# A change to a kernel

A Trainium2 kernel in raw Bass. Each change is traced through the code before it is run; then its result is given, and at the end why.

## The inputs

From the reference program:

~~~python
kernel_name = 'mk_xattn_ffn_d1_seqx_r4_12f050'
~~~

The reference program's inputs, by name, type and shape:

~~~text
x: float32 [8, 256, 512]
ctx_2048: float32 [8, 256, 512]
L0_xattn_time_decay: float32 [512]
L0_xattn_time_first: float32 [512]
L0_ffn_gate_kernel: float32 [512, 8]
L0_ffn_wi_0: float32 [8, 512, 512]
L0_ffn_wi_1: float32 [8, 512, 512]
L0_ffn_wo: float32 [8, 512, 512]
~~~

## The kernel

This version passes the check below. Parts that the changes do not touch are left out, as marked.

~~~python
from contextlib import ExitStack
import concourse.bass as bass
from concourse import mybir
P = 128
B, T, C = 8, 256, 512
NTOK = B * T
NT = NTOK // P
NC = C // P
GT = 4
NG = NT // GT
GW = GT * P
EX, M = 8, 512
NK = C // P
EPS = 1e-5
EXP_LN_SET = 6
CT = 5
CAP = CT * P
HW = CAP // 2
JT = NT
OOB = NTOK
OV = max(n * min(JT - CT, JT) if 2 * n <= 4 else (2 * NTOK + n * (P - 1)) // P - CT * n
         for n in range(1, EX + 1) if n <= 2 or (2 * NTOK + n * (P - 1)) // P - CT * n > 0)
F32, F32R = mybir.dt.float32, mybir.dt.float32r
BF16, I32, U32 = mybir.dt.bfloat16, mybir.dt.int32, mybir.dt.uint32
ALU, ACT, AX = mybir.AluOpType, mybir.ActivationFunctionType, mybir.AxisListType
def build(nc, x, ctx, decay, first, gate, wi0, wi1, wo, out):
    weights = [w.rearrange("e (k p) m -> e p k m", p=P) for w in (wi0, wi1, wo)]
    x_in = x.rearrange("b (h p) c -> p (b h) c", p=P)
    v_in = ctx.rearrange("b (h p) c -> p (b h) c", p=P)
    out_rows = out.rearrange("b t c -> (b t) c")
    xn_rows = nc.dram_tensor("xn_rows", [NTOK, C], F32, kind="Internal").ap()
    table = nc.dram_tensor("table", [EX * NTOK, 2], I32, kind="Internal").ap()
    with ExitStack() as keep:
        def sb(name, shape, dt=F32, stack=keep):
            return stack.enter_context(nc.sbuf_tensor(name, shape, dt))
        def sem(name):
            return keep.enter_context(nc.semaphore(name))
# ... lines 38 to 41 left out
        before = sb("before", [P, P], BF16)
# ... lines 43 to 56 left out
        def sa(name, shape, dt=F32):
            return sb(name, shape, dt, phase_a)
        X = sa("X", [P, NT, C])
        K = sa("K", [P, GT, C])
        V = sa("V", [P, GT, C])
        decay_row = sa("decay_row", [P, NC, GW])
        f1 = sa("f1", [P, 2, GW])
        f2 = sa("f2", [P, 4, GW])
        vs = sa("vs", [P, 2, GW])
        g1 = sa("g1", [P, 2, GW])
        g2 = sa("g2", [P, 2, GW])
        st_a = sa("st_a", [P, 2, GW])
        st_b = sa("st_b", [P, 2, GW])
        Y = sa("Y", [P, NC, GW])
        XN = sa("XN", [P, GT, C])
        XNT = sa("XNT", [P, 2, NC, P])
# ... lines 73 to 76 left out
        ve = sa("ve", [P, NT]); r0 = sa("r0", [P, NT]); na = sa("na", [P, NT]); nb = sa("nb", [P, NT])
# ... lines 78 to 80 left out
        td = sa("td", [P, NC]); tf = sa("tf", [P, NC]); etd = sa("etd", [P, NC]); dd = sa("dd", [P, NC])
        ub1 = sa("ub1", [P, NC]); ub2 = sa("ub2", [P, NC])
        gk = sa("gk", [P, NC, EX])
# ... lines 84 to 98 left out
        def sbb(name, shape, dt=F32):
            return sb(name, shape, dt, phase_b)
# ... lines 101 to 113 left out
        def sc(name, shape, dt=F32):
            return sb(name, shape, dt, phase_c)
        o_idx = sc("o_idx", [P, 2], I32)
        o_x = sc("o_x", [P, C]); o_acc = sc("o_acc", [P, C]); o_xt = sc("o_xt", [P, NK, P])
        o_s = sc("o_s", [P, M]); o_h = sc("o_h", [P, M]); o_ht = sc("o_ht", [P, NK, P]); o_r = sc("o_r", [P, C])
        phase_c.close()
        bank = [keep.enter_context(nc.psum_tensor(f"bank{i}", [P, 512], F32)) for i in range(8)]
        logits = bank[6][:, 0:GT * EX].rearrange("p (j e) -> p j e", e=EX)
        ranks = bank[6][:, 64:64 + GT * EX].rearrange("p (j e) -> p j e", e=EX)
        x_first = sem("x_first"); x_rest = sem("x_rest")
        small_loaded = sem("small_loaded")
        v_loaded = sem("v_loaded")
        blank_made = sem("blank_made"); table_blank = sem("table_blank")
        const_made = sem("const_made"); ident_made = sem("ident_made")
        decay_exp = sem("decay_exp"); dve_prologue = sem("dve_prologue")
        ln1 = sem("ln1"); ln1_act = sem("ln1_act"); ln1_stat = sem("ln1_stat"); ln1_sum = sem("ln1_sum")
# ... lines 130 to 132 left out
        f2_made = sem("f2_made")
        vs_made = sem("vs_made")
        b_scanned = sem("b_scanned")
        g1_made = sem("g1_made")
        a_scanned = sem("a_scanned")
        den_made = sem("den_made")
        g2_made = sem("g2_made")
        first_made = sem("first_made")
        num_made = sem("num_made")
        y_made = sem("y_made")
# ... lines 143 to 186 left out
        LN1_STEPS = 4
        ROUTE_STEPS = 21
        def apart(engine):
            engine.sem_inc(waits_ended, 1)
        block = keep.enter_context(nc.Block())
        @block.sync
        def _(sp):
            sp.dma_start(X[:, 0:GT, :], x_in[:, 0:GT, :]).then_inc(x_first, 16)
            sp.dma_start(td[:, :], decay).then_inc(small_loaded, 16)
            sp.dma_start(tf[:, :], first).then_inc(small_loaded, 16)
            sp.dma_start(gk[:, :, :], gate).then_inc(small_loaded, 16)
            sp.dma_start(V[:, :, :], v_in[:, 0:GT, :]).then_inc(v_loaded, 16)
            sp.dma_start(X[:, GT:NT, :], x_in[:, GT:NT, :]).then_inc(x_rest, 16)
            sp.wait_ge(blank_made, 2)
            sp.dma_start(table.rearrange("(p n) w -> p n w", p=P), blank[:, :, :]).then_inc(table_blank, 16)
            for m in range(3):
                sp.dma_start(raw[:, m, :, :], weights[m][0]).then_inc(raw_loaded[m], 16)
            def store(b):
                for j in range(GT):
                    t = b * GT + j
                    sp.wait_ge(x1_made, t + 5)
                    sp.dma_start(out_rows[bass.ds(t * P, P), :], X[:, t, :]).then_inc(x1_stored, 16)
                for j in range(GT):
                    t = b * GT + j
                    sp.wait_ge(xn_made, t + 1)
                    sp.dma_start(xn_rows[bass.ds(t * P, P), :], XN[:, j, :]).then_inc(xn_stored[j], 16)
                for j in range(GT):
                    sp.wait_ge(xn_stored[j], b * 16 + 16)
                sp.sem_inc(xn_free, 1)
            sp.wait_ge(v_turned, NC)
            sp.dma_start(V[:, :, :], v_in[:, GT:2 * GT, :]).then_inc(v_loaded, 16)
            with sp.Fori(1, NG - 1) as s:
                store(s - 1)
                sp.wait_ge(v_turned, (s + 1) * NC)
                sp.dma_start(V[:, :, :], v_in[:, bass.ds((s + 1) * GT, GT), :]).then_inc(v_loaded, 16)
            store(NG - 2)
            store(NG - 1)
            sp.wait_ge(rec_stored, 16 * 2 * GT * (NG + 1))
            sp.dma_start(lists[:, 0:EX * JT, :].rearrange("p (e j) w -> p e (j w)", e=EX),
                         table.rearrange("(e p j) w -> p e (j w)", e=EX, p=P)).then_inc(lists_loaded, 16)
            with sp.Fori(1, EX) as e:
                for m in range(3):
                    sp.wait_ge(wl_made, (e - 1) * 3 * NK + NK * (m + 1))
                    sp.dma_start(raw[:, m, :, :], weights[m][e]).then_inc(raw_loaded[m], 16)
            sp.wait_ge(over_ready, 1)
            over = sp.value_load(tiles_over[0:1, 0:1], min_val=0, max_val=OV)
            with sp.If(over > 0):
                with sp.Fori(0, OV) as k:
                    sp.wait_ge(o_fin, k + 1)
                    e = sp.value_load(over_expert[0:1, bass.ds(k, 1)], min_val=0, max_val=EX - 1)
                    for m in range(3):
                        sp.dma_start(raw[:, m, :, :], weights[m][e]).then_inc(o_w, 16)
        @block.gpsimd
        def _(pool):
# ... lines 241 to 265 left out
            pool.wait_ge(table_blank, 16)
            def store_entries(n):
                for i in n:
                    j, c = i // 2, i % 2
                    pool.indirect_dma_start(table, bass.IndirectOffsetOnAxis(ap=row[:, j, c:c + 1], axis=0),
                                            rec[:, j, c, :], None, bounds_check=last_entry,
                                            oob_is_err=False).then_inc(rec_stored, 16)
            last_entry, last_token = pool.to_reg(EX * NTOK - 1), pool.to_reg(NTOK - 1)
            def first_steps(s, c):
                if c == 0:
                    pool.wait_ge(y_turned, s * GT + 1)
                apart(pool)
                pool.tensor_copy(Y[:, c, 0:GW:T], vs[:, c % 2, 0:GW:T]).then_inc(first_made, 1)
            def group(s, stores):
                for c in range(NC):
                    un = s * NC + c
                    vb, fb, gb = vs[:, c % 2, :], f2[:, c, :], g2[:, c % 2, :]
                    pool.wait_ge(vs_made, un + 3)
                    pool.wait_ge(f2_made, un + 3)
                    pool.wait_ge(y_made, un + 3)
                    pool.tensor_tensor(gb, fb, vb, ALU.mult).then_inc(g2_made, 1)
                    pool.wait_ge(b_scanned, un + 3)
                    fv = fb.rearrange("p (b t) -> p b t", t=T)[:, :, 1:T]
                    sv = st_b[:, c % 2, :].rearrange("p (b t) -> p b t", t=T)[:, :, 1:T]
                    pool.wait_ge(g2_made, un + 1)
                    pool.tensor_tensor(fv, fv, sv, ALU.add).then_inc(den_made, 1)
                    if c == 1:
                        first_steps(s, 0)
                    if c > 0:
                        first_steps(s, c)
                    if stores and c > 0:
                        if c == 1:
                            pool.wait_ge(row_init, 2)
                            pool.wait_ge(rows_made, s)
                            apart(pool)
                        store_entries(range((c - 1) * 2 * GT // (NC - 1), c * 2 * GT // (NC - 1)))
                for i in range(3):
                    pool.wait_ge(wh_made, s * 3 + i + 1)
                    h, l, r = (z.rearrange("p m k n -> p (m k) n")[:, bass.ds(s * 3 + i, 1), :]
                               for z in (wh[0], wl[0], raw))
                    pool.tensor_tensor(l, r, h.bitcast(F32), ALU.subtract).then_inc(wl_made, 1)
            group(0, False)
            with pool.Fori(1, NG) as s:
                group(s, True)
            for g in (NG - 2, NG - 1):
                pool.wait_ge(rows_made, g + 2)
                apart(pool)
                store_entries(range(2 * GT))
            pool.wait_ge(phase_a_done, 3)
            for j in range(GT):
                pool.wait_ge(xn_stored[j], 16 * NG)
            pool.wait_ge(x1_stored, 16 * NT)
            pool.memset(xg[:, :, :], 0.0).then_inc(b_cleared, 1)
            pool.memset(acc[:, :, :], 0.0).then_inc(b_cleared, 1)
# ... lines 320 to 327 left out
            def gather_x(p, i):
                r, j = i // CT, i % CT
                if j == 0:
                    pool.tensor_copy(idx[:, r, :], lists_e[:, p * 2 + r, 0:CT, 0]).then_inc(idx_made, 1)
                    pool.wait_ge(idx_made, p * 2 + r + 1)
                pool.wait_ge(xg_turned, p * 2 * CT + i + 1)
                apart(pool)
                pool.indirect_dma_start(xg[:, i % 2, :], None, xn_rows,
                                        bass.IndirectOffsetOnAxis(ap=idx[:, r, j:j + 1], axis=0),
                                        bounds_check=last_token, oob_is_err=False).then_inc(xg_loaded[i % 2], 16)
# ... lines 338 to 389 left out
        def _(act):
            act.add_instruction(mybir.InstLoadActFuncSet(name=nc.get_next_instruction_name(),
                                                         act_func_set_id=EXP_LN_SET))
            act.wait_ge(small_loaded, 48)
            act.activation(etd[:, :], td[:, :], ACT.Exp).then_inc(decay_exp, 1)
            act.wait_ge(decay_exp, 1)
            act.activation(dd[:, :], etd[:, :], ACT.Exp, scale=-1.0).then_inc(decay_exp, 1)
            def first_inv_sqrt(start, log, v, n):
                act.wait_ge(ln1, n * (LN1_STEPS + 2) + 1)
                act.activation(log, v, ACT.Ln).then_inc(ln1_act, 1)
                act.wait_ge(ln1_act, n * 2 + 1)
                act.activation(start, log, ACT.Exp, scale=-0.5).then_inc(ln1_act, 1)
                act.wait_ge(ln1, (n + 1) * (LN1_STEPS + 2))
            def exponentials(s, c):
                un = s * NC + c
                act.wait_ge(k_turned, un + 1)
                act.wait_ge(b_scanned, un + 1)
                act.activation(f1[:, c % 2, :], bank[c % 2][:, :], ACT.Exp, bias=ub1[:, c:c + 1])
                act.wait_ge(y_made, un + 1)
                act.activation(f2[:, c, :], bank[c % 2][:, :], ACT.Exp, bias=ub2[:, c:c + 1]).then_inc(f2_made, 1)
                act.wait_ge(v_turned, un + 1)
                act.wait_ge(first_made, un + 1)
                act.activation(vs[:, c % 2, :], bank[2 + c % 2][:, :], ACT.Copy).then_inc(vs_made, 1)
            def inverse(s, c):
                un = s * NC + c
                fv = f2[:, c, :].rearrange("p (b t) -> p b t", t=T)[:, :, 1:T]
                act.wait_ge(den_made, un + 3)
                act.activation(fv, fv, ACT.Ln).then_inc(ln_made, 1)
                act.wait_ge(ln_made, un + 1)
                act.activation(fv, fv, ACT.Exp, scale=-1.0).then_inc(rden_made, 1)
            def normalise(g):
                for j in range(GT):
                    t = g * GT + j
                    act.activation(K[:, j, :], X[:, t, :], ACT.Identity, bias=nm1[:, bass.ds(t, 1)],
                                   scale=rs1[:, bass.ds(t, 1)]).then_inc(k_ready, 1)
            def normalised(b):
                act.wait_ge(xn_free, b + 1)
                act.wait_ge(ln2, (b + 1) * (LN1_STEPS + 2))
                for j in range(GT):
                    act.activation(XN[:, j, :], X[:, b * GT + j, :], ACT.Identity, bias=nm2[:, j:j + 1],
                                   scale=rs2[:, j:j + 1]).then_inc(xn_made, 1)
            def turned_norm(b, tiles):
                for j in tiles:
                    t = b * GT + j
                    act.wait_ge(xn_turned, t + 1)
                    act.wait_ge(gated, t + 1)
                    act.activation(XNT[:, j % 2, :, :], bank[4 + j % 2].rearrange("p (k n) -> p k n", n=P),
                                   ACT.Copy).then_inc(xnt_made, 1)
            def group(s, front, back, more):
                b = s - 1
                if front:
                    exponentials(s, 0)
                if back:
                    inverse(b, NC - 1)
                if front:
                    exponentials(s, 1)
                    inverse(s, 0)
                if front:
                    exponentials(s, 2)
                if back:
                    act.wait_ge(ln2, b * (LN1_STEPS + 2) + 1)
                    act.activation(lnv2[:, :], ve2[:, :], ACT.Ln).then_inc(ln2_act, 1)
                    act.wait_ge(ln2_act, b * 2 + 1)
                    act.activation(q0[:, :], lnv2[:, :], ACT.Exp, scale=-0.5).then_inc(ln2_act, 1)
                if front:
                    inverse(s, 1)
                    exponentials(s, 3)
                if not back:
                    first_inv_sqrt(r0[:, GT:NT], lnv[:, GT:NT], ve[:, GT:NT], 1)
                if back:
                    normalised(b)
                    turned_norm(b, (0, 1))
                if front:
                    inverse(s, 2)
                    for i in range(3):
                        if i == 0:
                            for m in range(3):
                                act.wait_ge(raw_loaded[m], 16)
                        act.activation(wh[0].rearrange("p m k n -> p (m k) n")[:, bass.ds(s * 3 + i, 1), :],
                                       raw.rearrange("p m k n -> p (m k) n")[:, bass.ds(s * 3 + i, 1), :],
                                       ACT.Copy).then_inc(wh_made, 1)
                if back:
                    turned_norm(b, (2, 3))
                if more:
                    act.wait_ge(k_turned, (s + 1) * NC)
                    normalise(s + 1)
                if back:
                    act.wait_ge(delta_made, b + 1)
                    act.activation(e2[:, :], dlt[:, :], ACT.Exp).then_inc(e2_made, 1)
            first_inv_sqrt(r0[:, 0:GT], lnv[:, 0:GT], ve[:, 0:GT], 0)
            normalise(0)
            group(0, True, False, True)
            with act.Fori(1, NG - 1) as s:
                group(s, True, True, True)
            group(NG - 1, True, True, False)
            group(NG, False, True, False)
            act.wait_ge(e2_made, NG)
            act.sem_inc(phase_a_done, 1)
            act.wait_ge(phase_a_done, 3)
            act.wait_ge(b_cleared, 2)
            def x_high(p, i):
                r, j, tt = i // CT, i % CT, p * 2 * CT + i
                act.wait_ge(xg_turned, tt + 3)
                act.activation(xth[r][:, :, j * P:(j + 1) * P], bank[6 + i % 2].rearrange("p (k n) -> p k n", n=P),
                               ACT.Copy).then_inc(xh_made, 1)
            def w_high(p, r, n):
                e, m = p * 2 + r, n // NK
                if n == 0:
                    act.wait_ge(out_done, e * CT + 1)
                if n % NK == 0:
                    act.wait_ge(raw_loaded[m], (e + 2) * 16)
                act.activation(wh[1 - r][:, m, n % NK, :], raw[:, m, n % NK, :], ACT.Copy).then_inc(wh_made, 1)
            def h_high(p, r, l):
                hb = (p * 2 + r) * 2 * NK + l
                act.wait_ge(hm_made, hb + 3)
                act.activation(hth[:, l % NK, (l // NK) * HW:(l // NK + 1) * HW], hm[:, l % 2, :],
                               ACT.Copy).then_inc(hh_made, 1)
            def silu(p, r, l):
                hb = (p * 2 + r) * 2 * NK + l
                act.wait_ge(h0_done, hb + 1)
                act.wait_ge(hm_made, hb + 1)
                act.activation(sl[:, l % 2, :], bank[l % 2][:, 0:HW], ACT.Silu).then_inc(silu_made, 1)
# ... lines 512 to 543 left out
        def _(dve):
            def inv_sqrt(v, start, a, b, c, r, sem_, base, n):
                steps = (lambda: dve.tensor_tensor(a, start, start, ALU.mult),
                         lambda: dve.tensor_tensor(b, a, v, ALU.mult),
                         lambda: dve.tensor_scalar(c, b, -0.5, 1.5, ALU.mult, ALU.add),
                         lambda: dve.tensor_tensor(r, c, start, ALU.mult))
                for i in range(len(steps)):
                    steps[i]().then_inc(sem_, 1)
                    dve.wait_ge(sem_, base + i + 1)
            dve.memset(decay_row[:, :, :], 1.0).then_inc(dve_prologue, 1)
            dve.wait_ge(small_loaded, 48)
            dve.tensor_scalar(ub1[:, :], tf[:, :], 0.0, -1.0, ALU.max, ALU.mult)
            dve.tensor_scalar(ub2[:, :], tf[:, :], 0.0, None, ALU.min)
            def ln1_stats(g0, g1_, loaded, n, meanwhile=None):
                t0, t1 = g0 * GT, g1_ * GT
                dve.wait_ge(loaded, 16)
                for t in range(t0, t1):
                    dve.bn_stats(stat1[:, t, :], X[:, t, :]).then_inc(ln1_stat, 1)
            def ln1_sums(t0, t1, n):
                for t in range(t0, t1):
                    dve.wait_ge(ln1_stat, t + 1)
                    apart(dve)
                    ins = dve.bn_aggr(mv1[:, t, :], stat1[:, t, :])
                ins.then_inc(ln1_sum, 1)
                dve.wait_ge(ln1_sum, n + 1)
                dve.tensor_scalar(ve[:, t0:t1], mv1[:, t0:t1, 1], EPS, None, ALU.add).then_inc(ln1, 1)
            def ln1_finish(t0, t1, n):
                w = slice(t0, t1)
                dve.wait_ge(ln1_act, 2 * n + 2)
                dve.wait_ge(ln1, n * (LN1_STEPS + 2) + 1)
                inv_sqrt(ve[:, w], r0[:, w], na[:, w], nb[:, w], ncf[:, w], rs1[:, w], ln1,
                         n * (LN1_STEPS + 2) + 1, NT)
                dve.scalar_tensor_tensor(nm1[:, w], mv1[:, w, 0], -1.0, rs1[:, w], ALU.mult, ALU.mult).then_inc(ln1, 1)
            ln1_stats(0, 1, x_first, 0)
            ln1_sums(0, GT, 0)
            dve.wait_ge(decay_exp, 2)
            dve.wait_ge(dve_prologue, 1)
            for c in range(NC):
                last = dve.tensor_scalar(decay_row[:, c, :], decay_row[:, c, :], dd[:, c:c + 1], None, ALU.mult)
            last.then_inc(dve_prologue, 1)
            ln1_finish(0, GT, 0)
            dve.wait_ge(dve_prologue, 2)
            dve.memset(decay_row[:, :, T:T + 1], 0.0).then_inc(dve_prologue, 1)
            dve.wait_ge(dve_prologue, 3)
            dve.sem_inc(rows_made, 1)
            def finish_y(s, c):
                un = s * NC + c
                yv, nv, rv = (z.rearrange("p (b t) -> p b t", t=T)[:, :, 1:T]
                              for z in (Y[:, c, :], g2[:, c % 2, :], f2[:, c, :]))
                dve.wait_ge(num_made, un + 1)
                dve.wait_ge(rden_made, un + 1)
                if c == 0:
                    dve.wait_ge(y_turned, s * GT + 1)
                dve.tensor_tensor(yv, nv, rv, ALU.mult).then_inc(y_made, 1)
            def scans(s, c):
                un, q = s * NC + c, c % 2
                dve.wait_ge(f2_made, un + 3)
                dve.wait_ge(vs_made, un + 3)
                dve.tensor_tensor(g1[:, q, :], f1[:, q, :], vs[:, q, :], ALU.mult).then_inc(g1_made, 1)
                dve.wait_ge(den_made, un + 1)
                dve.tensor_tensor_scan(st_b[:, q, 1:GW], decay_row[:, c, 0:GW - 1], f1[:, q, 0:GW - 1], 0.0,
                                       ALU.mult, ALU.add).then_inc(b_scanned, 1)
                dve.wait_ge(g1_made, un + 1)
                dve.tensor_tensor_scan(st_a[:, q, 1:GW], decay_row[:, c, 0:GW - 1], g1[:, q, 0:GW - 1], 0.0,
                                       ALU.mult, ALU.add).then_inc(a_scanned, 1)
            def numerator(s, c):
                un, q = s * NC + c, c % 2
                gv, av = (z.rearrange("p (b t) -> p b t", t=T)[:, :, 1:T] for z in (g2[:, q, :], st_a[:, q, :]))
                dve.wait_ge(g2_made, un + 1)
                dve.wait_ge(a_scanned, un + 1)
                dve.tensor_tensor(gv, gv, av, ALU.add).then_inc(num_made, 1)
            def w_low(h, l, r):
                return dve.tensor_tensor(l, r, h.bitcast(F32), ALU.subtract)
            def routing(s):
                n = [0]
                def step(ins):
                    n[0] += 1
                    ins.then_inc(route, 1)
                    dve.wait_ge(route, s * ROUTE_STEPS + n[0])
                dve.wait_ge(gated, s * GT + GT + 2)
                dve.wait_ge(rec_stored, (s + 1) * 16 * 2 * GT)
                step(dve.tensor_copy(lg[:, :, :], logits))
                apart(dve)
                for j in range(GT):
                    ins = dve.max(m8[:, j, :], lg[:, j, :])
                step(ins)
                apart(dve)
                for j in range(GT):
                    ins = dve.max_index(i8[:, j, :], m8[:, j, :], lg[:, j, :])
                step(ins)
                dve.tensor_tensor(dlt[:, :], m8[:, :, 1], m8[:, :, 0], ALU.subtract).then_inc(delta_made, 1)
                step(dve.tensor_copy(idxf[:, :, :], i8[:, :, 0:2]))
                step(dve.tensor_tensor(oh[:, :, :, :],
                                       iota8[:, None, None, :].to_broadcast([P, GT, 2, EX]),
                                       idxf[:, :, :, None].to_broadcast([P, GT, 2, EX]), ALU.is_equal))
                step(dve.tensor_tensor(msk[:, :, :], oh[:, :, 0, :], oh[:, :, 1, :], ALU.add))
                for j in range(GT):
                    ins = dve.tensor_tensor(cum[:, j + 1, :], cum[:, j, :], msk[:, j, :], ALU.add)
                    if j < GT - 1:
                        step(ins)
                ins.then_inc(mask_made, 1)
                step(dve.tensor_scalar(ebs[:, :, :], i8[:, :, 0:2].bitcast(I32), NTOK.bit_length() - 1, None,
                                       ALU.logical_shift_left))
                dve.wait_ge(e2_made, s + 1)
                step(dve.tensor_scalar(e2p[:, :], e2[:, :], 1.0, None, ALU.add))
                step(dve.reciprocal(p1[:, :], e2p[:, :]))
                recf = rec.bitcast(F32)
                step(dve.tensor_copy(recf[:, :, 0, 1], p1[:, :]))
                step(dve.tensor_tensor(recf[:, :, 1, 1], p1[:, :], e2[:, :], ALU.mult))
                for q in range(2):
                    ins = dve.tensor_copy(rec[:, :, q, 0], tok[:, bass.ds(s * GT, GT)])
                step(ins)
                dve.wait_ge(ranked, s + 1)
                step(dve.tensor_tensor(ohr[:, :, :, :], oh[:, :, :, :],
                                       ranks[:, :, None, :].to_broadcast([P, GT, 2, EX]), ALU.mult))
                dve.tensor_copy(cum[:, 0, :], cum[:, GT, :]).then_inc(ranks_read, 1)
                step(dve.tensor_reduce(rk[:, :, :], ohr[:, :, :, :], AX.X, ALU.add))
                step(dve.tensor_copy(rki[:, :, :], rk[:, :, :]))
                step(dve.tensor_scalar(lo7[:, :, :], rki[:, :, :], P - 1, JT.bit_length() - 1,
                                       ALU.bitwise_and, ALU.logical_shift_left))
                step(dve.tensor_scalar(hi4[:, :, :], rki[:, :, :], P.bit_length() - 1, None,
                                       ALU.logical_shift_right))
                step(dve.tensor_tensor(lh[:, :, :], lo7[:, :, :], hi4[:, :, :], ALU.bitwise_or))
                dve.tensor_tensor(row[:, :, :], lh[:, :, :], ebs[:, :, :], ALU.bitwise_or).then_inc(rows_made, 1)
                assert n[0] == ROUTE_STEPS, n[0]
            dve.wait_ge(const_made, 2)
            def residual(b, tiles):
                for j in tiles:
                    t = b * GT + j
                    dve.wait_ge(y_turned, t + 2)
                    dve.tensor_tensor(X[:, t, :], X[:, t, :], bank[4 + j][:, :], ALU.add).then_inc(x1_made, 1)
                    if j % 2:
                        for i in (j - 1, j):
                            dve.wait_ge(x1_made, b * GT + i + 5)
                            apart(dve)
                            dve.bn_stats(stat2[:, i, :], X[:, b * GT + i, :]).then_inc(stat2_made, 1)
            def ln2_sums(b):
                for j in range(GT):
                    dve.wait_ge(stat2_made, b * GT + j + 1)
                    apart(dve)
                    ins = dve.bn_aggr(mv2[:, j, :], stat2[:, j, :])
                ins.then_inc(mv2_made, 1)
                dve.wait_ge(mv2_made, b + 1)
                dve.tensor_scalar(ve2[:, :], mv2[:, :, 1], EPS, None, ALU.add).then_inc(ln2, 1)
            def ln2_finish(b):
                dve.wait_ge(ln2_act, b * 2 + 2)
                dve.wait_ge(ln2, b * (LN1_STEPS + 2) + 1)
                inv_sqrt(ve2[:, :], q0[:, :], qa[:, :], qb[:, :], qc[:, :], rs2[:, :], ln2,
                         b * (LN1_STEPS + 2) + 1, GT)
                dve.scalar_tensor_tensor(nm2[:, :], mv2[:, :, 0], -1.0, rs2[:, :], ALU.mult, ALU.mult).then_inc(ln2, 1)
            def group(s, front, back):
                b = s - 1
                if front:
                    scans(s, 0)
                if back:
                    finish_y(b, NC - 1)
                if front:
                    numerator(s, 0)
                    scans(s, 1)
                if back:
                    residual(b, (0, 1))
                if front:
                    finish_y(s, 0)
                    numerator(s, 1)
                if back:
                    residual(b, (2, 3))
                    ln2_sums(b)
                if not back:
                    ln1_stats(1, NG, x_rest, 1)
                    ln1_sums(GT, NT, 1)
                if front:
                    scans(s, 2)
                    finish_y(s, 1)
                    numerator(s, 2)
                if back:
                    ln2_finish(b)
                if front:
                    scans(s, 3)
                if not back:
                    ln1_finish(GT, NT, 1)
                if front:
                    finish_y(s, 2)
                    numerator(s, 3)
                if back:
                    routing(b)
            group(0, True, False)
            with dve.Fori(1, NG) as s:
                group(s, True, True)
            group(NG, False, True)
            dve.wait_ge(rows_made, NG + 1)
            dve.wait_ge(totals_made, 1)
            dve.tensor_copy(totals[:, :], bank[6][:, 128:128 + EX]).then_inc(over_made, 1)
            dve.wait_ge(over_made, 1)
            dve.sem_inc(phase_a_done, 1)
            dve.wait_ge(phase_a_done, 3)
            dve.wait_ge(b_cleared, 2)
            def x_low(p, i):
                r, j, tt = i // CT, i % CT, p * 2 * CT + i
                dve.wait_ge(xh_made, tt + 1)
                dve.tensor_tensor(xtl[r][:, :, j * P:(j + 1) * P], bank[6 + i % 2].rearrange("p (k n) -> p k n", n=P),
                                  xth[r][:, :, j * P:(j + 1) * P].bitcast(F32), ALU.subtract).then_inc(xl_made, 1)
            def wl_chunk(p, r, n):
                e, m = p * 2 + r, n // NK
                dve.wait_ge(wh_made, (e + 1) * 3 * NK + n + 1)
                w_low(wh[1 - r][:, m, n % NK, :], wl[1 - r][:, m, n % NK, :], raw[:, m, n % NK, :]).then_inc(wl_made, 1)
            def h_low(p, r, l):
                hb = (p * 2 + r) * 2 * NK + l
                w = slice((l // NK) * HW, (l // NK + 1) * HW)
                dve.wait_ge(hh_made, hb + 1)
                dve.tensor_tensor(htl[:, l % NK, w], hm[:, l % 2, :], hth[:, l % NK, w].bitcast(F32),
                                  ALU.subtract).then_inc(hl_made, 1)
            def gated_product(p, r, l):
                hb = (p * 2 + r) * 2 * NK + l
                dve.wait_ge(silu_made, hb + 3)
                dve.wait_ge(h1_done, hb + 1)
                dve.tensor_tensor(hm[:, l % 2, :], bank[2 + l % 2][:, 0:HW], sl[:, l % 2, :],
                                  ALU.mult).then_inc(hm_made, 1)
            listf = lists.bitcast(F32)
            def finish(p, r, j):
                e = p * 2 + r
                tt = e * CT + j
                dve.wait_ge(out_done, tt + 2)
                dve.wait_ge(acc_loaded[j], (e + 1) * 16)
                dve.scalar_tensor_tensor(acc[:, j, :], bank[4 + (r * CT + j) % 2][:, :],
                                         listf[:, e * JT + j, 1:2], acc[:, j, :],
                                         ALU.mult, ALU.add).then_inc(fin_made, 1)
            def expert(p, r, last):
                nxt = [(p, CT + j) if r == 0 else (p + 1, j) for j in range(CT)]
# ... lines 772 to 793 left out
            def step(ins):
                n[0] += 1
                ins.then_inc(over_made, 1)
                dve.wait_ge(over_made, n[0])
# ... lines 798 to 819 left out
            with dve.If(over > 0):
                with dve.Fori(0, OV) as k:
                    dve.wait_ge(o_sm, k + 1)
                    dve.wait_ge(o_h01, k + 1)
                    dve.wait_ge(o_copied, k * 3 + 3)
                    dve.tensor_tensor(o_h[:, :], bank[2][:, :], o_s[:, :], ALU.mult).then_inc(o_hm, 1)
                    dve.wait_ge(o_out, k + 1)
                    dve.wait_ge(o_ain, k * 16 + 16)
                    dve.scalar_tensor_tensor(o_r[:, :], bank[4][:, :], o_idx.bitcast(F32)[:, 1:2], o_acc[:, :],
                                             ALU.mult, ALU.add).then_inc(o_fin, 1)
        @block.tensor
        def _(pe):
            pe.wait_ge(ident_made, 2)
            pe.wait_ge(const_made, 2)
            pe.wait_ge(small_loaded, 48)
            def turn_kv(s, c):
                un = s * NC + c
                ch = slice(c * P, (c + 1) * P)
                if c == 0:
                    pe.wait_ge(k_ready, s * GT + GT)
                pe.wait_ge(f2_made, un + 1)
                for j in range(GT):
                    ins = pe.transpose(bank[c % 2][:, j * P:(j + 1) * P], K[:, j, ch], ident[:, :])
                ins.then_inc(k_turned, 1)
                if c == 0:
                    pe.wait_ge(v_loaded, s * 16 + 16)
                pe.wait_ge(vs_made, un + 1)
                for j in range(GT):
                    ins = pe.transpose(bank[2 + c % 2][:, j * P:(j + 1) * P], V[:, j, ch], ident[:, :])
                ins.then_inc(v_turned, 1)
            def turn_y(b):
                pe.wait_ge(y_made, b * NC + NC + 4)
                pe.wait_ge(first_made, b * NC + NC + 2)
                pe.wait_ge(xnt_made, b * GT + 2)
                pe.wait_ge(ranks_read, b + 1)
                for j in range(GT):
                    pe.wait_ge(x1_made, b * GT + j + 1)
                    for c in range(NC):
                        ins = pe.transpose(bank[4 + j][:, c * P:(c + 1) * P], Y[:, c, j * P:(j + 1) * P],
                                           ident[:, :])
                    ins.then_inc(y_turned, 1)
            def turn_norm(b, j):
                t = b * GT + j
                pe.wait_ge(xn_made, t + 1)
                pe.wait_ge(xnt_made, t + 1)
                pe.wait_ge(x1_made, b * GT + GT + 4)
                for c in range(NC):
                    ins = pe.transpose(bank[4 + j % 2][:, c * P:(c + 1) * P], XN[:, j, c * P:(c + 1) * P], ident[:, :])
                ins.then_inc(xn_turned, 1)
            def router(b, j):
                pe.wait_ge(xnt_made, b * GT + j + 3)
                for c in range(NC):
                    ins = pe.matmul(logits[:, j, :], XNT[:, j % 2, c, :], gk[:, c, :],
                                    start=(c == 0), stop=(c == NC - 1))
                ins.then_inc(gated, 1)
            def group(s, front, back, more):
                b = s - 1
                if front:
                    turn_kv(s, 1)
                if back:
                    turn_y(b)
                if front:
                    turn_kv(s, 2)
                    turn_kv(s, 3)
                if back:
                    for j in (0, 2):
                        turn_norm(b, j)
                        turn_norm(b, j + 1)
                        router(b, j)
                        router(b, j + 1)
                if more:
                    turn_kv(s + 1, 0)
                if back:
                    pe.wait_ge(mask_made, b + 1)
                    pe.matmul(ranks, before[:, :], msk[:, :, :], start=True, stop=False)
                    pe.matmul(ranks, ones[:, :], cum[:, 0:GT, :], start=False, stop=True).then_inc(ranked, 1)
            turn_kv(0, 0)
            group(0, True, False, True)
            with pe.Fori(1, NG - 1) as s:
                group(s, True, True, True)
            group(NG - 1, True, True, False)
            group(NG, False, True, False)
            pe.wait_ge(ranks_read, NG + 1)
            pe.matmul(bank[6][:, 128:128 + EX], ones[:, :], cum[:, 0, :], start=True, stop=True).then_inc(totals_made, 1)
            pe.wait_ge(totals_made, 1)
            pe.sem_inc(phase_a_done, 1)
            pe.wait_ge(over_made, 1)
            pe.wait_ge(b_cleared, 2)
            def turn_x(p, i):
                tt = p * 2 * CT + i
                pe.wait_ge(xg_loaded[i % 2], (p * CT + i // 2 + 1) * 16)
                pe.wait_ge(xl_made, tt + 1)
                for c in range(NK):
                    ins = pe.transpose(bank[6 + i % 2][:, c * P:(c + 1) * P], xg[:, i % 2, c * P:(c + 1) * P],
                                       ident[:, :])
                ins.then_inc(xg_turned, 1)
            def split_product(dst, parts):
                terms = [t for lh_, ll_, rh_, rl_ in parts for t in ((lh_, rh_), (lh_, rl_), (ll_, rh_))]
                for i, (a, b_) in enumerate(terms):
                    ins = pe.matmul(dst, a, b_, start=(i == 0), stop=(i == len(terms) - 1))
                return ins
# ... lines 921 to 936 left out
            def output(p, r, j):
                e = p * 2 + r
                tw = slice(j * P, (j + 1) * P)
                if j == 0:
                    pe.wait_ge(wl_made, (e + 1) * 3 * NK)
                pe.wait_ge(hl_made, e * 2 * NK + (NK if (j + 1) * P <= HW else 2 * NK))
                pe.wait_ge(fin_made, e * CT + j + 1)
                split_product(bank[4 + (r * CT + j) % 2][:, :],
                              [(hth[:, k, tw], htl[:, k, tw], wh[r][:, 2, k, :], wl[r][:, 2, k, :])
                               for k in range(NK)]).then_inc(out_done, 1)
            def expert(p, r, last):
                nxt = [(p, CT + j) if r == 0 else (p + 1, j) for j in range(CT)]
                for l in range(2 * NK):
                    hidden(p, r, l)
                    if 1 <= l < 1 + CT and not last:
                        turn_x(*nxt[l - 1])
                for j in range(CT):
                    output(p, r, j)
# ... lines 955 to 986 left out
def kernel(x, ctx_2048, L0_xattn_time_decay, L0_xattn_time_first, L0_ffn_gate_kernel,
# ... lines 988 to 1002 left out
    args = [nc.dram_tensor(n, a.shape, mybir.dt.from_np(a.dtype), kind="ExternalInput").ap()
            for n, a in arrays.items()]
    out = nc.dram_tensor("out_x", (B, T, C), F32, kind="ExternalOutput").ap()
# ... lines 1006 to 1009 left out
~~~

## The check

Each version is built for the chip and then run in the instruction-level simulator with its race detector on. The run must end, and the outputs must be finite and agree with the reference within bounds. A version can fail by a data race, a semaphore race, a deadlock, NaN or inf, wrong values, a read of memory that it has not written, or a refusal by the build. The simulator fills memory that was never written with NaN and refuses most reads of bytes that still belong to an earlier tile.

## Change 1, to the kernel above

~~~diff
--- before.py
+++ after.py
@@ -120,7 +120,7 @@
         bank = [keep.enter_context(nc.psum_tensor(f"bank{i}", [P, 512], F32)) for i in range(8)]
         logits = bank[6][:, 0:GT * EX].rearrange("p (j e) -> p j e", e=EX)
         ranks = bank[6][:, 64:64 + GT * EX].rearrange("p (j e) -> p j e", e=EX)
-        x_first = sem("x_first"); x_rest = sem("x_rest")
+        x_loaded = [sem(f"x_loaded{g}") for g in range(NG)]
         small_loaded = sem("small_loaded")
         v_loaded = sem("v_loaded")
         blank_made = sem("blank_made"); table_blank = sem("table_blank")
@@ -191,12 +191,14 @@
         block = keep.enter_context(nc.Block())
         @block.sync
         def _(sp):
-            sp.dma_start(X[:, 0:GT, :], x_in[:, 0:GT, :]).then_inc(x_first, 16)
-            sp.dma_start(td[:, :], decay).then_inc(small_loaded, 16)
-            sp.dma_start(tf[:, :], first).then_inc(small_loaded, 16)
-            sp.dma_start(gk[:, :, :], gate).then_inc(small_loaded, 16)
-            sp.dma_start(V[:, :, :], v_in[:, 0:GT, :]).then_inc(v_loaded, 16)
-            sp.dma_start(X[:, GT:NT, :], x_in[:, GT:NT, :]).then_inc(x_rest, 16)
+            for g in range(NG):
+                sp.dma_start(X[:, g * GT:(g + 1) * GT, :], x_in[:, g * GT:(g + 1) * GT, :]).then_inc(x_loaded[g], 16)
+                if g == 0:
+                    sp.dma_start(td[:, :], decay).then_inc(small_loaded, 16)
+                    sp.dma_start(tf[:, :], first).then_inc(small_loaded, 16)
+                    sp.dma_start(gk[:, :, :], gate).then_inc(small_loaded, 16)
+                if g == 1:
+                    sp.dma_start(V[:, :, :], v_in[:, 0:GT, :]).then_inc(v_loaded, 16)
             sp.wait_ge(blank_made, 2)
             sp.dma_start(table.rearrange("(p n) w -> p n w", p=P), blank[:, :, :]).then_inc(table_blank, 16)
             for m in range(3):
@@ -276,37 +278,44 @@
                     pool.wait_ge(y_turned, s * GT + 1)
                 apart(pool)
                 pool.tensor_copy(Y[:, c, 0:GW:T], vs[:, c % 2, 0:GW:T]).then_inc(first_made, 1)
-            def group(s, stores):
-                for c in range(NC):
-                    un = s * NC + c
-                    vb, fb, gb = vs[:, c % 2, :], f2[:, c, :], g2[:, c % 2, :]
-                    pool.wait_ge(vs_made, un + 3)
-                    pool.wait_ge(f2_made, un + 3)
-                    pool.wait_ge(y_made, un + 3)
-                    pool.tensor_tensor(gb, fb, vb, ALU.mult).then_inc(g2_made, 1)
-                    pool.wait_ge(b_scanned, un + 3)
-                    fv = fb.rearrange("p (b t) -> p b t", t=T)[:, :, 1:T]
-                    sv = st_b[:, c % 2, :].rearrange("p (b t) -> p b t", t=T)[:, :, 1:T]
-                    pool.wait_ge(g2_made, un + 1)
-                    pool.tensor_tensor(fv, fv, sv, ALU.add).then_inc(den_made, 1)
-                    if c == 1:
-                        first_steps(s, 0)
-                    if c > 0:
-                        first_steps(s, c)
-                    if stores and c > 0:
-                        if c == 1:
+            def unit(s, c):
+                un = s * NC + c
+                vb, fb, gb = vs[:, c % 2, :], f2[:, c, :], g2[:, c % 2, :]
+                pool.wait_ge(vs_made, un + 3)
+                pool.wait_ge(f2_made, un + 3)
+                pool.wait_ge(y_made, un + 3)
+                pool.tensor_tensor(gb, fb, vb, ALU.mult).then_inc(g2_made, 1)
+                pool.wait_ge(b_scanned, un + 3)
+                fv = fb.rearrange("p (b t) -> p b t", t=T)[:, :, 1:T]
+                sv = st_b[:, c % 2, :].rearrange("p (b t) -> p b t", t=T)[:, :, 1:T]
+                pool.wait_ge(g2_made, un + 1)
+                pool.tensor_tensor(fv, fv, sv, ALU.add).then_inc(den_made, 1)
+            def group(s, stores, more):
+                first_steps(s, 0)
+                first_steps(s, 1)
+                for c in (2, 3):
+                    unit(s, c)
+                    first_steps(s, c)
+                    if stores:
+                        if c == 2:
                             pool.wait_ge(row_init, 2)
                             pool.wait_ge(rows_made, s)
                             apart(pool)
-                        store_entries(range((c - 1) * 2 * GT // (NC - 1), c * 2 * GT // (NC - 1)))
+                        store_entries(range((c - 2) * GT, (c - 1) * GT))
                 for i in range(3):
                     pool.wait_ge(wh_made, s * 3 + i + 1)
                     h, l, r = (z.rearrange("p m k n -> p (m k) n")[:, bass.ds(s * 3 + i, 1), :]
                                for z in (wh[0], wl[0], raw))
                     pool.tensor_tensor(l, r, h.bitcast(F32), ALU.subtract).then_inc(wl_made, 1)
-            group(0, False)
-            with pool.Fori(1, NG) as s:
-                group(s, True)
+                if more:
+                    unit(s + 1, 0)
+                    unit(s + 1, 1)
+            unit(0, 0)
+            unit(0, 1)
+            group(0, False, True)
+            with pool.Fori(1, NG - 1) as s:
+                group(s, True, True)
+            group(NG - 1, True, False)
             for g in (NG - 2, NG - 1):
                 pool.wait_ge(rows_made, g + 2)
                 apart(pool)
@@ -438,14 +447,10 @@
             def group(s, front, back, more):
                 b = s - 1
                 if front:
-                    exponentials(s, 0)
-                if back:
-                    inverse(b, NC - 1)
-                if front:
-                    exponentials(s, 1)
                     inverse(s, 0)
-                if front:
                     exponentials(s, 2)
+                if not back:
+                    first_inv_sqrt(r0[:, GT:NT], lnv[:, GT:NT], ve[:, GT:NT], 1)
                 if back:
                     act.wait_ge(ln2, b * (LN1_STEPS + 2) + 1)
                     act.activation(lnv2[:, :], ve2[:, :], ACT.Ln).then_inc(ln2_act, 1)
@@ -454,8 +459,6 @@
                 if front:
                     inverse(s, 1)
                     exponentials(s, 3)
-                if not back:
-                    first_inv_sqrt(r0[:, GT:NT], lnv[:, GT:NT], ve[:, GT:NT], 1)
                 if back:
                     normalised(b)
                     turned_norm(b, (0, 1))
@@ -473,11 +476,18 @@
                 if more:
                     act.wait_ge(k_turned, (s + 1) * NC)
                     normalise(s + 1)
+                    exponentials(s + 1, 0)
+                if front:
+                    inverse(s, 3)
+                if more:
+                    exponentials(s + 1, 1)
                 if back:
                     act.wait_ge(delta_made, b + 1)
                     act.activation(e2[:, :], dlt[:, :], ACT.Exp).then_inc(e2_made, 1)
             first_inv_sqrt(r0[:, 0:GT], lnv[:, 0:GT], ve[:, 0:GT], 0)
             normalise(0)
+            exponentials(0, 0)
+            exponentials(0, 1)
             group(0, True, False, True)
             with act.Fori(1, NG - 1) as s:
                 group(s, True, True, True)
@@ -554,10 +564,9 @@
             dve.wait_ge(small_loaded, 48)
             dve.tensor_scalar(ub1[:, :], tf[:, :], 0.0, -1.0, ALU.max, ALU.mult)
             dve.tensor_scalar(ub2[:, :], tf[:, :], 0.0, None, ALU.min)
-            def ln1_stats(g0, g1_, loaded, n, meanwhile=None):
-                t0, t1 = g0 * GT, g1_ * GT
-                dve.wait_ge(loaded, 16)
-                for t in range(t0, t1):
+            def ln1_stats(g):
+                dve.wait_ge(x_loaded[g], 16)
+                for t in range(g * GT, (g + 1) * GT):
                     dve.bn_stats(stat1[:, t, :], X[:, t, :]).then_inc(ln1_stat, 1)
             def ln1_sums(t0, t1, n):
                 for t in range(t0, t1):
@@ -574,7 +583,7 @@
                 inv_sqrt(ve[:, w], r0[:, w], na[:, w], nb[:, w], ncf[:, w], rs1[:, w], ln1,
                          n * (LN1_STEPS + 2) + 1, NT)
                 dve.scalar_tensor_tensor(nm1[:, w], mv1[:, w, 0], -1.0, rs1[:, w], ALU.mult, ALU.mult).then_inc(ln1, 1)
-            ln1_stats(0, 1, x_first, 0)
+            ln1_stats(0)
             ln1_sums(0, GT, 0)
             dve.wait_ge(decay_exp, 2)
             dve.wait_ge(dve_prologue, 1)
@@ -586,6 +595,8 @@
             dve.memset(decay_row[:, :, T:T + 1], 0.0).then_inc(dve_prologue, 1)
             dve.wait_ge(dve_prologue, 3)
             dve.sem_inc(rows_made, 1)
+            for g in range(1, NG):
+                ln1_stats(g)
             def finish_y(s, c):
                 un = s * NC + c
                 yv, nv, rv = (z.rearrange("p (b t) -> p b t", t=T)[:, :, 1:T]
@@ -691,15 +702,8 @@
                 inv_sqrt(ve2[:, :], q0[:, :], qa[:, :], qb[:, :], qc[:, :], rs2[:, :], ln2,
                          b * (LN1_STEPS + 2) + 1, GT)
                 dve.scalar_tensor_tensor(nm2[:, :], mv2[:, :, 0], -1.0, rs2[:, :], ALU.mult, ALU.mult).then_inc(ln2, 1)
-            def group(s, front, back):
+            def group(s, front, back, more):
                 b = s - 1
-                if front:
-                    scans(s, 0)
-                if back:
-                    finish_y(b, NC - 1)
-                if front:
-                    numerator(s, 0)
-                    scans(s, 1)
                 if back:
                     residual(b, (0, 1))
                 if front:
@@ -708,28 +712,36 @@
                 if back:
                     residual(b, (2, 3))
                     ln2_sums(b)
-                if not back:
-                    ln1_stats(1, NG, x_rest, 1)
-                    ln1_sums(GT, NT, 1)
                 if front:
                     scans(s, 2)
                     finish_y(s, 1)
                     numerator(s, 2)
                 if back:
                     ln2_finish(b)
+                else:
+                    ln1_finish(GT, NT, 1)
                 if front:
                     scans(s, 3)
-                if not back:
-                    ln1_finish(GT, NT, 1)
-                if front:
                     finish_y(s, 2)
                     numerator(s, 3)
+                if more:
+                    scans(s + 1, 0)
+                if front:
+                    finish_y(s, 3)
+                if more:
+                    numerator(s + 1, 0)
+                    scans(s + 1, 1)
                 if back:
                     routing(b)
-            group(0, True, False)
-            with dve.Fori(1, NG) as s:
-                group(s, True, True)
-            group(NG, False, True)
+            scans(0, 0)
+            numerator(0, 0)
+            scans(0, 1)
+            ln1_sums(GT, NT, 1)
+            group(0, True, False, True)
+            with dve.Fori(1, NG - 1) as s:
+                group(s, True, True, True)
+            group(NG - 1, True, True, False)
+            group(NG, False, True, False)
             dve.wait_ge(rows_made, NG + 1)
             dve.wait_ge(totals_made, 1)
             dve.tensor_copy(totals[:, :], bank[6][:, 128:128 + EX]).then_inc(over_made, 1)
@@ -874,8 +886,6 @@
                 ins.then_inc(gated, 1)
             def group(s, front, back, more):
                 b = s - 1
-                if front:
-                    turn_kv(s, 1)
                 if back:
                     turn_y(b)
                 if front:
@@ -889,11 +899,13 @@
                         router(b, j + 1)
                 if more:
                     turn_kv(s + 1, 0)
+                    turn_kv(s + 1, 1)
                 if back:
                     pe.wait_ge(mask_made, b + 1)
                     pe.matmul(ranks, before[:, :], msk[:, :, :], start=True, stop=False)
                     pe.matmul(ranks, ones[:, :], cum[:, 0:GT, :], start=False, stop=True).then_inc(ranked, 1)
             turn_kv(0, 0)
+            turn_kv(0, 1)
             group(0, True, False, True)
             with pe.Fori(1, NG - 1) as s:
                 group(s, True, True, True)
~~~

### Trace

1. The hunks, in order.
- Semaphores: `x_first`, `x_rest` become `x_loaded[0..3]`.
- SP: X arrives in four DMAs of four tiles; the `small_loaded` loads follow g=0 and the V load follows g=1.
- Pool: `unit(s, c)` is split from `group`; units 0 and 1 of the next group run at the end of the current one; entry stores are `range(0,4)` at c=2 and `range(4,8)` at c=3; `first_steps` 0 and 1 open the group.
- Act: `exponentials` 0 and 1 and `inverse(s, 3)` move to the end of the group; `first_inv_sqrt(..., 1)` moves ahead of `inverse(s, 1)`.
- DVE: statistics for g=1..3 run before the scans; `ln1_sums(GT, NT, 1)` precedes group 0; `ln1_finish(GT, NT, 1)` stands after `numerator(0, 2)`; `finish_y(s, 3)`, scans and numerator for s+1 move into group s.
- PE: `turn_kv(s+1, 1)` moves behind `turn_kv(s+1, 0)`; `turn_kv(0, 1)` is in the prologue.

2. Loads. `ln1_stats(g)` waits `x_loaded[g]` at 16 and reads tiles 4g..4g+3, exactly what that DMA writes. Each semaphore belongs to one DMA, so the full 16 means landed data, as the Trainium skill states on the DMA page. X is later read by `normalise(s+1)`, which follows the `ln1` waits. Two more semaphores against the 256 on the core, of which some are reserved, looks harmless, although some declarations are left out.

3. Initial counts. The seeding lines are left out, but slot arithmetic implies them. Pool waits `f2_made >= un+3` for unit un's own data, so `f2_made` and `vs_made` start at 2. `den_made >= un+3` in `inverse` gives 2 for `den_made`. Slot reuse gives `y_made` 4 and `first_made` 2. `ln_made >= un+1`, waited just after unit un's own increment, means 0. `finish_y` waits `rden_made >= un+1` for its own inverse, so that starts at 0; a larger start would let `finish_y` read f2 before its reciprocal is formed.

4. Pool slots. Does `unit(s+1, 0)` overwrite g2[0] too early? It waits `y_made >= un+3`, un = 4(s+1), which includes `finish_y(s, 2)`, the last reader of that slot. `unit(s+1, 1)` likewise waits for `finish_y(s, 3)`, which DVE issues without needing that unit. Can vs[0] be overwritten before `first_steps(s, 0)` reads it? `exponentials(s, 2)` waits `first_made >= 4s+3`, which with the seed of 2 includes first (s,0). Closed by that wait.

5. Entry stores. `range((c - 2) * GT, (c - 1) * GT)` gives 0..3 and 4..7, eight DMAs per group, 128 counts. `routing(b)` waits `rec_stored >= (b+1)*128`; at group 1 that is 128. Pool reaches the stores of group 1 after units 2 and 3 of group 1, and DVE reaches routing only after serving those units. `rows_made >= s` at s=1 is met by the initial `sem_inc`. No cycle here.

6. PE. `turn_kv(0, 1)` waits `f2_made >= 2` and `vs_made >= 2`, both met by the seeds, and uses banks 1 and 3. `turn_kv(s+1, 1)` needs `exponentials(s, 3)`, which Act performs in group s before it waits for K to be free. It does not read `msk` or `cum`, so standing before the `ranks` matmuls adds no dependence on routing.

7. Act in group 0. Question: does the moved `first_inv_sqrt` meet its wait? The Act stream after `normalise(0)` is:
 - `exponentials(0, 0)`, `exponentials(0, 1)`
 - `inverse(0, 0)`, leaving `rden_made` = 1
 - `exponentials(0, 2)`
 - `first_inv_sqrt(..., 1)`
 - `inverse(0, 1)`, which would make `rden_made` = 2.

 Inside with n=1: `act.wait_ge(ln1, n * (LN1_STEPS + 2) + 1)` is 7; Ln and Exp take `ln1_act` to 4; then `act.wait_ge(ln1, (n + 1) * (LN1_STEPS + 2))` is 12.

8. Who raises `ln1`? The first batch gives 1 from sums, 4 from `inv_sqrt` and 1 from nm1, total 6. `ln1_sums(GT, NT, 1)` in the DVE prologue gives 7, so the first wait passes. Counts 8 to 12 come only from `ln1_finish(GT, NT, 1)`: four steps and the final `scalar_tensor_tensor`.

9. DVE in group 0, `back` False: `finish_y(0, 0)`, `numerator(0, 1)`, `scans(0, 2)`, `finish_y(0, 1)`, `numerator(0, 2)`, then the `else` arm with `ln1_finish(GT, NT, 1)`.
 - `finish_y(0, 0)` needs `rden_made >= 1`, met by `inverse(0, 0)`.
 - `scans(0, 2)` needs `f2_made >= 5`, met by `exponentials(0, 2)`.
 - `finish_y(0, 1)` has un=1 and waits `rden_made >= 2`.

 The second inverse stands behind Act's wait for `ln1 >= 12`, while counts 8 to 12 stand behind DVE's wait for `rden_made >= 2`. Both streams stop.

10. Could another line break the cycle? `rden_made` is raised in the printed code only inside `inverse`, on Act. The later `ln1` counts come only from DVE. In the earlier order Act ran `inverse(0, 1)` and `exponentials(0, 3)` before `first_inv_sqrt`, so DVE passed `finish_y(0, 1)` and `scans(0, 3)` and reached `ln1_finish`. DVE's finish moved from after `scans(0, 3)` to before it, but still after `finish_y(0, 1)`, whereas Act's call moved above `inverse(0, 1)`. Engine queues are in order for both, so no reordering rescues it.

11. Is anything met earlier? Up to that point f1[0] is rewritten by `exponentials(0, 2)` after `b_scanned >= 3`, and f2[2] is a fresh slot. vs[0] waits for `first_steps(0, 0)`, which needs only the seeded `y_turned >= 1`, and Pool reaches it after units 0 and 1. DVE supplies `scans(0, 1)` before the group, so those units finish. No race appears on this path.

12. Weighing: the cycle in steps 7 to 9 occurs on every schedule in group 0, ahead of any loop. The remaining moved code traced clean. The forecast is a hang: Act held at `ln1 >= 12`, DVE at `rden_made >= 2`, with Pool, PE and SP stopping behind them.

Verdict before the run: it deadlocks (chance of passing: 3 in 100).

### Result

The version deadlocked.

~~~text
DeadlockException: Deadlock detected!
simulate(): machine quiescent with 6 timeline(s) still parked — deadlock:
  Core 0: DVE waits for ACT, ACT waits for DVE.
  The program has branches, so an instruction said to be still to come may never run.
  Core 0: DVE is stuck at I-1846 (TensorTensor, kernel.py:608): rden_made (Sem130) is 1 and must be >= 2. ACT I-964 (Activation, kernel.py:428) would add 1, but comes 2 instructions after I-961, where ACT is stuck; 10 more instructions would add to it.
  Core 0: ACT is stuck at I-961 (EventSemaphore, just before kernel.py:426): ln1 (Sem112) is 7 and must be >= 12. DVE I-1852 (TensorTensor, kernel.py:556) would add 1, but comes 4 instructions after I-1846, where DVE is stuck; 4 more instructions would add to it.
  Core 0: SP is stuck at I-5010 (FusedRegOps, just before kernel.py:210): x1_made (Sem132) is 4 and must be >= 5. DVE I-1906 (TensorTensor, kernel.py:685) would add 1, but comes 33 instructions after I-1846, where DVE is stuck; 11 more instructions would add to it.
  Core 0: PE is stuck at I-3168 (EventSemaphore, just before kernel.py:854): k_ready (Sem116) is 4 and must be >= 8. ACT I-984 (Activation, kernel.py:432) would add 1, but comes 14 instructions after I-961, where ACT is stuck; 7 more instructions would add to it.
  Core 0: PL is stuck at I-369 (EventSemaphore, just before kernel.py:287): vs_made (Sem120) is 5 and must be >= 6. ACT I-972 (Activation, kernel.py:421) would add 1, but comes 7 instructions after I-961, where ACT is stuck; 8 more instructions would add to it.
~~~

## Trying a fix

Steps 7 to 9 found it: ACT at I-961 holds `ln1` at 7 against 12, above `inverse(0, 1)`, while DVE at I-1846, in `finish_y(0, 1)`, holds `rden_made` at 1 against 2. The second inverse must precede Act's wait for `ln1_finish`.

~~~diff
--- before.py
+++ after.py
@@ -450,6 +450,4 @@
                     inverse(s, 0)
                     exponentials(s, 2)
-                if not back:
-                    first_inv_sqrt(r0[:, GT:NT], lnv[:, GT:NT], ve[:, GT:NT], 1)
                 if back:
                     act.wait_ge(ln2, b * (LN1_STEPS + 2) + 1)
@@ -459,4 +457,6 @@
                 if front:
                     inverse(s, 1)
+                    if not back:
+                        first_inv_sqrt(r0[:, GT:NT], lnv[:, GT:NT], ve[:, GT:NT], 1)
                     exponentials(s, 3)
                 if back:
~~~

Act now raises `rden_made` to 2 before it waits for `ln1`. DVE can pass `finish_y(0, 1)` and `numerator(0, 2)`, neither of which needs `exponentials(0, 3)`, and then take `ln1` to 12. All counts stay unchanged. The risk is a second fault in the rotated loop, but its slot and order waits trace clean under the implied initial counts. Chance of passing: 88 in 100.

The patched version passed the check.

The run confirms that the patched order ends without deadlock or race in the simulator; it was not run on a chip. It cures the fault and gives up the helper's place ahead of `inverse(s, 1)`. "must precede" holds only for DVE's printed order: `ln1_finish(GT, NT, 1)` ahead of `finish_y(0, 1)` would also break the cycle. The forecast's "implied initial counts" are inferred from the printed waits, since the lines that set them are left out.

## Why change 1 failed

The deciding rule comes from the code and the message: each wait stands ahead of the other's increment in its own stream, so neither can end. Before the change, Act ran `inverse(s, 1)` and `exponentials(s, 3)` ahead of the helper and its trailing wait, so DVE could reach `ln1_finish`. A chip would hang too, since the Trainium skill's hang page lists an unsatisfiable set of semaphore waits as a cause (not run).

The trace in hindsight. The forecast was right. Steps 7 to 9 decided it, and they hold. Step 3 inferred the seeds from the printed waits, since the seeding lines are left out. The message's `rden_made` of 1 after one inverse supports the zero start, and its `vs_made` of 5 after `exponentials(0, 0)` to `exponentials(0, 2)` supports that start of 2; the pass is consistent with the other seeds without showing them. Steps 2, 4, 5, 6 and 11 closed the moved loads, Pool units, stores and transposes. The failing run stopped in group 0 and could not test the later groups, but the patched version keeps those moves and passed the simulator. The trace named no second fault.

To carry over. When a helper call is moved earlier on one engine, check the waits at its end as well as at its start: for each, find the increment on the other engine and everything that engine must pass first, including increments the moved call now stands ahead of.
